# A change to a kernel

A Trainium2 kernel in Tile for eight cores. Each change is traced through the code before it is run; then its result is given, and at the end why.

## The inputs

From the reference program:

~~~python
kernel_name = 'mk_metaformer_d1_conv_nchw512_r2_ff7dfa'
~~~

The reference program's inputs, by name, type and shape, before any split over the cores:

~~~text
x: bfloat16 [4, 256, 32, 32]
L0_conv_gn_gamma: bfloat16 [256]
L0_conv_gn_beta: bfloat16 [256]
L0_conv_qkv_w: bfloat16 [768, 256, 16]
L0_conv_qkv_b: bfloat16 [768]
L0_conv_proj_w: bfloat16 [256, 256, 5]
L0_conv_proj_b: bfloat16 [256]
~~~

## The kernel

This version passes the check below. Parts that the changes do not touch are left out, as marked.

~~~python
from contextlib import ExitStack
from itertools import chain
import concourse.bass as bass
import concourse.tile as tile
from concourse import mybir
from concourse.libnrt import PhysicalAddress, logical_to_physical_core_id, get_dma_mask_from_physical
BF = mybir.dt.bfloat16
F32 = mybir.dt.float32
I32 = mybir.dt.int32
ALU = mybir.AluOpType
ACTF = mybir.ActivationFunctionType
AX = mybir.AxisListType
# ... lines 13 to 25 left out
def _phys(arm, rank):
    base = arm.logical - arm.logical % 8
    return logical_to_physical_core_id(base + rank, arm.node_id_4, trn_type="TRN2")
def _pick(mask, taken, n):
    got = [e for e in range(16) if (mask >> e) & 1 and not (taken >> e) & 1][:n]
    assert len(got) == n
    return sum(1 << e for e in got)
def kernel(tc, ins, outs):
# ... lines 34 to 42 left out
    V, S, P, T, Y = nc.vector, nc.scalar, nc.gpsimd, nc.tensor, nc.sync
    xf = x4[:, :, :, :].rearrange("b c h w -> b c (h w)")
    with (
        tc.sbuf_pool(name="const", bufs=1) as cp,
        tc.sbuf_pool(name="wts", bufs=1) as wp,
        tc.sbuf_pool(name="work", bufs=2) as kp,
        tc.sbuf_pool(name="shared", bufs=1) as sp,
        tc.psum_pool(name="ps", bufs=1) as pp,
    ):
        S.preload_act_table_set("natural_log_exp_and_others")
        x_sb = []
        for b in range(2):
            xt = cp.tile([128, 2, 1024], BF, name=f"x{b}")
            x_sb.append(xt)
        def load_x(b):
            for ct in range(2):
                Y.dma_start(out=x_sb[b][:, ct, :], in_=xf[b, ct * 128:(ct + 1) * 128, :])
        load_x(0)
        wn = wp.tile([128, 256, 16], BF, name="wn")
        for ch in range(2):
            Y.dma_start(out=wn[:, ch * 128:(ch + 1) * 128, :], in_=qkv_w[0:128, ch * 128:(ch + 1) * 128, :])
        gb = cp.tile([128, 2, 2], BF, name="gb")
        Y.dma_start(out=gb[:, 0, :], in_=gam[:].rearrange("(t p) -> p t", p=128))
        Y.dma_start(out=gb[:, 1, :], in_=bet[:].rearrange("(t p) -> p t", p=128))
        wvn = wp.tile([128, 128, 16], BF, name="wvn")
        for ct in range(2):
            Y.dma_start(out=wvn[ct * 64:(ct + 1) * 64, :, :], in_=qkv_w[128:192, ct * 128:(ct + 1) * 128, :])
        load_x(1)
        qb16 = cp.tile([128, 2], BF, name="qb16")
        P.memset(qb16[:], 0.0)
        Y.dma_start(out=qb16[:, 0:1], in_=qkv_b[0:128].rearrange("(p o) -> p o", o=1))
        Y.dma_start(out=qb16[0:64, 1:2], in_=qkv_b[128:192].rearrange("(p o) -> p o", o=1))
        pn = wp.tile([128, 2, 256, 5], BF, name="pn")
        for ot in range(2):
            Y.dma_start(out=pn[:, ot], in_=pw_d[ot * 128:(ot + 1) * 128, :, :])
        pb16 = cp.tile([128, 256], BF, name="pb16")
# ... lines 79 to 88 stand in the diff
        P.memset(gind[:], 1.0)
        P.affine_select(out=gind[:], in_=gind[:], compare_op=ALU.is_ge, fill=0.0, base=0,
                        pattern=[[-8, 16]], channel_multiplier=1)
        P.affine_select(out=gind[:], in_=gind[:], compare_op=ALU.is_ge, fill=0.0, base=7,
                        pattern=[[8, 16]], channel_multiplier=-1)
        eps_t = cp.tile([128, 2], F32, name="eps_t")
        P.memset(eps_t[:, 0:1], 1e-5)
        P.memset(eps_t[:, 1:2], 1e-6)
        ident = cp.tile([128, 128], BF, name="ident")
        P.memset(ident[:], 0.0)
        P.affine_select(out=ident[:], in_=ident[:], compare_op=ALU.not_equal, fill=1.0, base=0,
                        pattern=[[-1, 128]], channel_multiplier=1)
        eights = cp.tile([128, 32], BF, name="eights")
        P.memset(eights[:], 8.0)
        co_t = []
        for b in range(2):
            c = cp.tile([128, 8, 6], BF, name=f"co{b}")
            P.memset(c[:, :, 4], 0.0)
            co_t.append(c)
        exp_g = cp.tile([32, 256], F32, name="exp_g")
        P.memset(exp_g[:], 1.0)
        P.affine_select(out=exp_g[:], in_=exp_g[:], compare_op=ALU.is_ge, fill=0.0, base=0,
                        pattern=[[1, 256]], channel_multiplier=-8)
        P.affine_select(out=exp_g[:], in_=exp_g[:], compare_op=ALU.is_ge, fill=0.0, base=7,
                        pattern=[[-1, 256]], channel_multiplier=8)
        Z, QK, KZ, VT, HB = [], [], [], [], []
        for b in range(2):
            z = cp.tile([128, 4, 2, L], BF, name=f"z{b}")
            P.memset(z[:, :, :, 0:2], 0.0)
            P.memset(z[:, :, :, 257:260], 0.0)
            Z.append(z)
        gbf = cp.tile([128, 2, 2], F32, name="gbf")
        qbf = cp.tile([128, 2], F32, name="qbf")
# ... lines 122 to 128 stand in the diff
            qk = cp.tile([128, 1024], BF, name=f"qk{b}")
            kz = cp.tile([128, 1024], BF, name=f"kz{b}")
            QK.append(qk)
# ... lines 132 to 149 stand in the diff
        P.affine_select(out=iab[:, 1], in_=iab[:, 1], compare_op=ALU.not_equal, fill=1.0, base=-64,
                        pattern=[[-1, 64]], channel_multiplier=1)
        ci = cp.tile([128, 5, 16], I32, name="ci")
        P.iota(ci[:, 0], pattern=[[-255, 16]], base=4096, channel_multiplier=0)
        P.iota(ci[:, 1], pattern=[[-240, 16]], base=4096, channel_multiplier=0)
        P.iota(ci[:, 2], pattern=[[-255, 16]], base=4096, channel_multiplier=0)
# ... lines 156 to 162 stand in the diff
        P.memset(mask[:, 1:2], 240)
        P.memset(mask[:, 2:3], 15)
        P.tensor_copy(out=gbf[:], in_=gb[:])
        def clear():
# ... lines 167 to 174 stand in the diff
        def wq_tr(ct, b1):
            ps = pp.tile([128, 8, 128], BF, name="wtr", tag="cv", bufs=4)
            for b0 in range(2):
                for j in range(4):
                    k = 4 * j + 2 * b1 + b0
                    T.transpose(ps[:, b0 * 4 + j, :], wn[:, ct * 128:(ct + 1) * 128, k], ident[:])
            return ps
        def wq_ev(ct, b1, ps, eng):
            dst = wqk[:, ct, 6 * b1:6 * b1 + 3:2].rearrange("p i j o -> p i (j o)")
            sv = ps[:].rearrange("p (i j) o -> p i (j o)", i=2)
            if eng is S:
                S.copy(out=dst, in_=sv)
            else:
                V.tensor_copy(out=dst, in_=sv)
        def wq_comb(ct):
            w = wqk[:, ct].rearrange("p i j o -> p i (j o)")
            V.tensor_tensor(out=w[:, 1:8:6], in0=w[:, 0:7:6], in1=w[:, 2:9:6], op=ALU.add)
            V.tensor_tensor(out=w[:, 4], in0=w[:, 1], in1=w[:, 7], op=ALU.add)
        def wq_comb_p(ct, o, a, c, E=P):
            w = wqk[:, ct].rearrange("p i j o -> p i (j o)")
            E.tensor_tensor(out=w[:, o], in0=w[:, a], in1=w[:, c], op=ALU.add)
        def weights_v():
            for b1 in range(2):
                ps = pp.tile([128, 8, 128], BF, name="wvt", tag="s", bufs=2)
                for b0 in range(2):
                    for sl in range(4):
                        j = (sl // 2) + 2 * (sl % 2)
                        k = 4 * j + 2 * b1 + b0
                        T.transpose(ps[:, b0 * 4 + sl, :], wvn[:, :, k], ident[:])
                for b0 in range(2):
                    i = 6 * b1 + 2 * b0
                    dst = wv[:, :, i].rearrange("p t j (h o) -> p t (j h) o", h=2)
                    sv = ps[:, b0 * 4:b0 * 4 + 4].rearrange("p s (t o) -> p t s o", t=2)
                    S.copy(out=dst, in_=sv)
                yield
            for ct in range(2):
                w = wv[:, ct].rearrange("p i j o -> p i (j o)")
                V.tensor_tensor(out=w[:, 1:8:6], in0=w[:, 0:7:6], in1=w[:, 2:9:6], op=ALU.add)
                V.tensor_tensor(out=w[:, 3:6], in0=w[:, 0:3], in1=w[:, 6:9], op=ALU.add)
        def weights_p():
            for ct in range(2):
                for k0 in (0, 4):
                    ks = list(range(k0, min(k0 + 4, 5)))
                    ps = pp.tile([128, 8, 128], BF, name="wpt", tag="s", bufs=2)
                    for i, k in enumerate(ks):
                        for ot in range(2):
                            T.transpose(ps[:, i * 2 + ot, :], pn[:, ot, ct * 128:(ct + 1) * 128, k], ident[:])
                    n = len(ks)
                    S.copy(out=pT[:, ct, k0:k0 + n, :].rearrange("p k o -> p (k o)"),
                           in_=ps[:, 0:2 * n].rearrange("p a o -> p (a o)"))
                    yield
        def norm(b):
            xs = x_sb[b]
            xsq = kp.tile([128, 2, 1024], BF, name="xsq", tag="xsq", bufs=2)
            for ct in range(2):
                if b == 1 and ct == 1:
                    yield 0
                    S.activation(out=xsq[:, ct], in_=xs[:, ct], func=ACTF.Square)
                else:
                    E = V if b == 0 else P
                    E.tensor_tensor(out=xsq[:, ct], in0=xs[:, ct], in1=xs[:, ct], op=ALU.mult)
            yield 0
            pss = pp.tile([128, 2, 8], F32, name="pss", tag="av", bufs=1)
            for q, sr in ((0, xs), (1, xsq)):
                for j in range(8):
                    for ct in range(2):
                        T.matmul(pss[:, q, j:j + 1], lhsT=sr[:, ct, j * 128:(j + 1) * 128], rhs=ones[:],
                                 start=ct == 0, stop=ct == 1)
            yield 1
            pst = pp.tile([128, 8, 4, 16], F32, name="pst", tag="ptr", bufs=1)
            for q, sr in ((0, xs), (1, xsq)):
                for j in range(8):
                    for ct in range(2):
                        T.matmul(pst[:, j, 2 * q + ct, :], lhsT=sr[:, ct, j * 128:(j + 1) * 128], rhs=gind[:],
                                 start=True, stop=True)
            me = kp.tile([128, 8], F32, name="me", tag="me")
            V.tensor_scalar(out=me[:], in0=pss[:, 0], scalar1=1.0 / 256, scalar2=None, op0=ALU.mult)
            var = kp.tile([128, 8], F32, name="var", tag="var")
            V.scalar_tensor_tensor(out=var[:], in0=pss[:, 0], scalar=-1.0, in1=me[:], op0=ALU.mult, op1=ALU.mult)
            V.tensor_tensor(out=var[:], in0=pss[:, 1], in1=var[:], op=ALU.add)
            r = kp.tile([128, 8], F32, name="r", tag="r")
            S.activation(out=r[:], in_=var[:], func=ACTF.Ln, bias=eps_t[:, 1:2], scale=1.0 / 256)
            S.activation(out=r[:], in_=r[:], func=ACTF.Exp, scale=-0.5)
            gs = kp.tile([128, 8, 4, 16], BF, name="gs", tag="gs")
            S.copy(out=gs[:], in_=pst[:])
            yield 2
            co = co_t[b]
            V.tensor_copy(out=co[:, :, 0], in_=r[:])
            V.scalar_tensor_tensor(out=co[:, :, 2], in0=me[:], scalar=-1.0, in1=r[:], op0=ALU.mult, op1=ALU.mult)
            yield 3
# ... lines 265 to 267 left out
            def pg_mm():
                pg = pp.tile([32, 2], F32, name="pg", tag="av", bufs=1)
                PG.append(pg)
                n = 0
                for j in range(8):
                    for lhsT, c in ((gs[:, j, 0:2, :].rearrange("p t g -> p (t g)"), 0), (eights[:], 2),
                                    (gs[:, j, 2:4, :].rearrange("p t g -> p (t g)"), 4)):
                        T.matmul(pg[:], lhsT=lhsT, rhs=co[:, j, c:c + 2], start=n == 0, stop=n == 23)
                        n += 1
            def uhalf(hf, q):
                sl = slice(hf * 512, hf * 512 + 512)
                V.tensor_tensor(out=u[:, :, sl], in0=(u if q else xs)[:, :, sl],
                                in1=rb[:, q, sl].unsqueeze(1).to_broadcast([128, 2, 512]),
                                op=ALU.add if q else ALU.mult)
            for hf in range(2):
                for q in range(2):
                    prb = pp.tile([128, 512], F32, name="prb", tag="s", bufs=2)
                    for jj in range(4):
                        j = hf * 4 + jj
                        T.matmul(prb[:, jj * 128:(jj + 1) * 128], lhsT=co[:, j, 2 * q:2 * q + 1].to_broadcast([128, 128]),
                                 rhs=ident[:], start=True, stop=True)
                    S.copy(out=rb[:, q, hf * 512:(hf + 1) * 512], in_=prb[:])
                if hf == 0:
                    nmr = kp.tile([128, 8], F32, name="nmr", tag="nmr")
                    V.scalar_tensor_tensor(out=nmr[:], in0=me[:], scalar=-1.0, in1=r[:], op0=ALU.mult, op1=ALU.mult)
                    V.tensor_tensor(out=co[:, :, 5], in0=r[:], in1=r[:], op=ALU.mult)
                    V.tensor_tensor(out=co[:, :, 3], in0=nmr[:], in1=nmr[:], op=ALU.mult)
                    V.scalar_tensor_tensor(out=co[:, :, 1], in0=nmr[:], scalar=2.0, in1=r[:], op0=ALU.mult, op1=ALU.mult)
                    yield 4
                    pg_mm()
                    yield 5
            yield 6
            gm = kp.tile([32, 2], F32, name="gm", tag="gm")
            V.tensor_scalar(out=gm[:], in0=PG[0][:], scalar1=1.0 / 8192, scalar2=None, op0=ALU.mult)
            uhalf(0, 0)
            gv = kp.tile([32, 1], F32, name="gv", tag="gv")
            V.tensor_tensor(out=gv[:], in0=gm[:, 0:1], in1=gm[:, 0:1], op=ALU.mult)
            uhalf(0, 1)
            V.tensor_tensor(out=gv[:], in0=gm[:, 1:2], in1=gv[:], op=ALU.subtract)
            S.activation(out=gv[:], in_=gv[:], func=ACTF.Ln, bias=eps_t[0:32, 0:1])
            S.activation(out=gm[:, 1:2], in_=gv[:], func=ACTF.Exp, scale=-0.5)
            yield 7
            pe = pp.tile([128, 2, 2], F32, name="pe", tag="av", bufs=1)
            for ct in range(2):
                T.matmul(pe[:, ct, :], lhsT=exp_g[:, ct * 128:(ct + 1) * 128], rhs=gm[:], start=True, stop=True)
# ... lines 313 to 320 left out
            for ct in range(2):
                uv = u[:, ct].rearrange("p (n f) -> p f n", f=4)
                na = 2 if b == 0 else 3
                S.activation(out=z[:, 0:na, ct, 2:258], in_=uv[:, 1:1 + na], func=ACTF.Identity,
                             scale=ad[:, 0, ct:ct + 1], bias=ad[:, 1, ct:ct + 1])
# ... lines 326 to 332 left out
        def pre(b):
# ... lines 334 to 339 left out
            def sh(a):
# ... lines 341 to 358 left out
        def conv_qk(b):
            O = {}
            for i0 in (0, 1, 2):
# ... lines 362 to 367 left out
                for n1, (i1, dst) in enumerate(order):
                    i = 3 * i1 + i0
                    n = 0
                    for ct in range(2):
                        for j in range(4):
                            T.matmul(dst, lhsT=wqk[:, ct, i, j, :], rhs=G[b][i][:, ct, j:j + 256],
                                     start=n == 0, stop=n == 7)
                            n += 1
                    if i1 == 1:
                        if i0 == 1:
                            S.activation(out=s1[:], in_=m1[:], func=ACTF.Identity, bias=qbf[:, 0:1])
                        else:
                            S.copy(out=s1[:], in_=m1[:])
                    if n1 != 2:
                        yield
                o = kp.tile([128, 2, 256], F32, name=f"o{i0}", tag=f"o{i0}", bufs=1)
                V.tensor_tensor(out=o[:], in0=mA[:], in1=s1[:].unsqueeze(1).to_broadcast([128, 2, 256]), op=ALU.add)
                O[i0] = o
                if i0 != 0:
                    a0 = i0 - 1
                    for half, dstt, E in ((0, QK[b], V), (1, KZ[b], V)):
                        ps = slice(half * 64, half * 64 + 64)
                        dv = dstt[0:64, :].rearrange("p (n a c) -> p c a n", a=2, c=2)[:, a0]
                        E.tensor_tensor(out=dv, in0=O[2 * a0][ps], in1=O[1][ps], op=ALU.add)
                yield
        VAB = {}
        def conv_v(b):
# ... lines 395 to 397 left out
            for i0 in (1, 0, 2):
                mt = {}
                for i1 in (1, 0, 2):
                    i = 3 * i1 + i0
                    mt[i1] = pp.tile([128, NV], F32, name=f"mv{i1}", tag="cv", bufs=4)
                    n = 0
                    for ct in range(2):
                        for j in range(2):
                            T.matmul(mt[i1][:], lhsT=wv[:, ct, i, j, :], rhs=G[b][i][:, ct, j:j + NV],
                                     start=n == 0, stop=n == 3)
                            n += 1
                    if i1 == 1:
                        s1 = kp.tile([128, NV], F32, name="s1v", tag="s1", bufs=2)
                        o = kp.tile([128, 2, NV], F32, name=f"ov{i0}", tag=f"o{i0}", bufs=1)
                        O[i0] = o
                        if i0 == 1:
                            S.activation(out=s1[:], in_=mt[1][:], func=ACTF.Identity, bias=qbf[:, 1:2])
                        else:
                            S.copy(out=s1[:], in_=mt[1][:])
                    else:
                        V.tensor_tensor(out=o[:, i1 // 2], in0=mt[i1][:], in1=s1[:], op=ALU.add)
                    if i1 != 2:
                        yield
                if i0 != 1:
                    a0 = 0 if i0 == 0 else 1
                    dv = vab[:].rearrange("p (n a c) -> p c a n", a=2, c=2)[:, a0]
                    V.tensor_tensor(out=dv, in0=o[:], in1=O[1][:], op=ALU.add)
                yield
        SQ = {}
        def squares(b, a0):
# ... lines 428 to 430 left out
            for q, a in ((0, QK[b]), (1, KZ[b])):
                o = SQ[b][:, q].rearrange("p (n a c) -> p c a n", a=2, c=2)[:, a0]
                i = a[:].rearrange("p (n a c) -> p c a n", a=2, c=2)[:, a0]
                if a0 == 0:
                    P.tensor_tensor(out=o, in0=i, in1=i, op=ALU.mult)
                else:
                    S.activation(out=o, in_=i, func=ACTF.Square)
        mxn = cp.tile([128, 2, 2], BF, name="mxn")
        flag = cp.tile([1, 1], I32, name="flag")
        def bound1(b):
            pn2 = pp.tile([128, 2, 8], F32, name="pn2", tag="av", bufs=1)
            for q in range(2):
                for j in range(8):
                    T.matmul(pn2[:, q, j:j + 1], lhsT=SQ[b][:, q, j * 128:(j + 1) * 128], rhs=ones[:],
                             start=True, stop=True)
            V.tensor_reduce(out=mxn[:, b], in_=pn2[:], axis=AX.X, op=ALU.max)
        def bound2():
            pr = pp.tile([1, 4, 128], F32, name="pr", tag="av", bufs=1)
            for i in range(4):
                T.matmul(pr[:, i, :], lhsT=mxn[:, i // 2, i % 2:i % 2 + 1], rhs=ident[:], start=True, stop=True)
# ... lines 451 to 453 left out
            V.tensor_tensor(out=m2[:], in0=m4[:, :, 0], in1=m4[:, :, 1], op=ALU.mult)
            m1 = kp.tile([1, 1], F32, name="mm", tag="mm")
            V.tensor_tensor(out=m1[:], in0=m2[:, 0:1], in1=m2[:, 1:2], op=ALU.max)
            V.tensor_scalar(out=flag[:], in0=m1[:], scalar1=SAFE, scalar2=None, op0=ALU.is_gt)
        def true_max():
            f = nc.values_load(flag[0:1, 0:1], engines=[PEE, DVEE], min_val=0, max_val=1,
                               skip_runtime_bounds_check_because="a comparison writes 0 or 1")
            with tc.If(f > 0):
                for b in range(2):
                    mh = kp.tile([128, 8, 2], F32, name="mh", tag="mh", bufs=1)
                    for t in range(8):
                        for h in range(2):
                            ps = pp.tile([128, 512], F32, name="fs", tag="s", bufs=2)
                            T.matmul(ps[:], lhsT=QK[b][:, t * 128:(t + 1) * 128], rhs=KZ[b][:, h * 512:(h + 1) * 512],
                                     start=True, stop=True)
                            V.tensor_reduce(out=mh[:, t, h:h + 1], in_=ps[:], axis=AX.X, op=ALU.max)
                    mb = kp.tile([128, 8], BF, name="mb", tag="mb", bufs=1)
                    V.tensor_reduce(out=mb[:], in_=mh[:], axis=AX.X, op=ALU.max)
                    for h in range(2):
                        pm = pp.tile([128, 512], F32, name="pm", tag="s", bufs=2)
                        for t in range(4):
                            V.tensor_copy(out=lsel[:, 64:65], in_=mb[:, h * 4 + t:h * 4 + t + 1])
                            T.matmul(pm[:, t * 128:(t + 1) * 128], lhsT=lsel[:], rhs=ident[:], start=True, stop=True)
                        V.tensor_scalar(out=QK[b][64:65, h * 512:(h + 1) * 512], in0=pm[64:65, :], scalar1=-1.0,
                                        scalar2=None, op0=ALU.mult)
        def vtrans(b):
            pv = pp.tile([128, 8, 64], F32, name="pv", tag="ptr", bufs=1)
            for s in range(8):
                T.matmul(pv[:, s, :], lhsT=VAB[b][:, s * 128:s * 128 + 128], rhs=iab[:, 0], start=True, stop=False)
                T.matmul(pv[:, s, :], lhsT=VAB[b][:, s * 128 + 8:s * 128 + 136], rhs=iab[:, 1], start=False, stop=True)
            V.tensor_copy(out=VT[b][:, :, 0:64], in_=pv[:])
        PT = {}
        def scores(b, hf):
            pt = kp.tile([128, 8, 512], BF, name="pt", tag="pt", bufs=3)
            PT[b, hf] = pt
            for s in range(8):
                ps = pp.tile([128, 512], F32, name="sc", tag="s", bufs=2)
                T.matmul(ps[:], lhsT=KZ[b][:, s * 128:(s + 1) * 128], rhs=QK[b][:, hf * 512:(hf + 1) * 512],
                         start=True, stop=True)
                S.activation(out=pt[:, s, :], in_=ps[:], func=ACTF.Exp, scale=0.125)
                yield
        def attend(b, hf):
            pt = PT[b, hf]
            pa = pp.tile([128, 4, 65], F32, name="pa", tag="av", bufs=1)
            for t in range(4):
                for s in range(8):
                    T.matmul(pa[:, t, :], lhsT=pt[:, s, t * 128:(t + 1) * 128], rhs=VT[b][:, s, :],
                             start=s == 0, stop=s == 7)
                if t < 3:
                    yield
            rec = kp.tile([128, 4], F32, name="rec", tag="rec")
            V.reciprocal(out=rec[:], in_=pa[:, :, 64])
            ht = kp.tile([128, 4, 64], BF, name="ht", tag="ht")
            V.tensor_tensor(out=ht[:], in0=pa[:, :, 0:64], in1=rec[:].unsqueeze(2).to_broadcast([128, 4, 64]),
                            op=ALU.mult)
            yield
# ... lines 510 to 525 stand in the diff
                V.bn_aggr(out=rr[:, tt, 0:2], in_=bs[:])
            S.activation(out=rr[:, :, 2], in_=rr[:, :, 1], func=ACTF.Ln, bias=eps_t[:, 1:2])
            S.activation(out=rr[:, :, 2], in_=rr[:, :, 2], func=ACTF.Exp, scale=-0.5)
            yield
            V.scalar_tensor_tensor(out=rr[:, :, 3], in0=rr[:, :, 0], scalar=-1.0, in1=rr[:, :, 2],
                                   op0=ALU.mult, op1=ALU.mult)
            V.tensor_scalar(out=rr[:, :, 2], in0=rr[:, :, 2], scalar1=1.0, scalar2=None, op0=ALU.add)
            for tt in range(2):
                V.tensor_scalar(out=res[:, tt], in0=px[:, tt], scalar1=rr[:, tt, 2:3], scalar2=rr[:, tt, 3:4],
                                op0=ALU.mult, op1=ALU.add)
                P.tensor_tensor(out=res[:, tt], in0=res[:, tt], in1=pbf[:], op=ALU.add)
            yield
            hl = kp.tile([128, 2, 2, 256], BF, name="hl", tag="hl")
            RES[b] = hl
            V.tensor_copy(out=hl[:, 0], in_=res[:])
# ... lines 541 to 681 stand in the diff
            def step(g, n=1):
                for _ in range(n):
                    next(g, None)
            def warm(n):
                w = pp.tile([128, 512], F32, name="warm", tag="cv", bufs=4)
                for i in range(n):
                    T.matmul(w[:], lhsT=ident[:], rhs=x_sb[0][:, 0, 0:512], start=True, stop=True)
            n0, n1 = norm(0), norm(1)
            p0, p1 = pre(0), pre(1)
            with tc.manual_schedule(engines={PEE, DVEE, ACTE, POOL}):
# ... lines 692 to 699 left out
                wq_ev(0, 1, w01, S)
# ... lines 701 to 705 left out
                run(n0)
                wq_ev(1, 0, w10, V)
                wq_ev(1, 1, w11, S)
# ... lines 709 to 711 left out
                warm(4)
# ... lines 713 to 720 left out
            with tc.manual_schedule(engines={PEE}), ExitStack() as stack:
                wvg = weights_v()
                c0, c1 = conv_qk(0), conv_qk(1)
                step(c0)
                step(n1, 3)
                run(p0)
                wq_comb_p(0, 5, 2, 8, V)
                wq_comb_p(1, 5, 2, 8, V)
                step(c0, 2)
# ... lines 730 to 737 stand in the diff
                run(c0)
                run(p1)
                wpg = weights_p()
                r0, r1 = resid(0), resid(1)
                squares(0, 0)
                squares(0, 1)
                step(c1)
                step(wvg)
                step(c1)
                step(wvg)
                step(c1)
                step(wvg)
                step(wpg)
                step(c1)
                step(wpg)
                step(c1)
                run(wpg)
                step(c1)
                squares(1, 0)
                step(c1, 2)
                run(c1)
                squares(1, 1)
                bound1(0)
                v0, v1 = conv_v(0), conv_v(1)
                step(v0, 5)
                bound1(1)
# ... lines 764 to 778 stand in the diff
                step(bg)
                step(a0, 2)
                step(bg)
                vtrans(1)
                step(bg)
                run(a0)
                step(bg)
                step(a1, 2)
                step(bg)
                step(a1, 2)
                step(bg)
                step(r0)
                step(bg)
# ... lines 792 to 838 stand in the diff
~~~

## The check

Each version is built for the chip and then run in the instruction-level simulator with its race detector on. The run must end, and the outputs must be finite and agree with the reference within bounds. A version can fail by a data race, a semaphore race, a deadlock, NaN or inf, wrong values, a read of memory that it has not written, or a refusal by the build. The simulator fills memory that was never written with NaN and refuses most reads of bytes that still belong to an earlier tile. Tile gives a tile its slot at its first write; tiles of one tag take their slots in the order in which the code first writes them, while other ready work may be reordered; a deadlock over slots is found when the kernel is built.

## Change 1, to the kernel above

~~~diff
--- before.py
+++ after.py
@@ -79,10 +79,11 @@
         Y.dma_start(out=pb16[:], in_=pb_d[:].rearrange("(o c) -> o c", o=1).to_broadcast([128, 256]))
         pid = Y.partition_id()
         head = pid % 4
-        xq = cp.tile([128, 2, 2, 256], BF, name="xq")
+        xq = cp.tile([128, 2, 2, 2, 128], BF, name="xq")
         for b in range(2):
             for ct in range(2):
-                Y.dma_start(out=xq[:, ct, b, :], in_=xf[b, ct * 128:(ct + 1) * 128, bass.ds(head * 256, 256)])
+                xv = xf[b, ct * 128:(ct + 1) * 128, :].rearrange("c (h t) -> c h t", h=2)
+                Y.dma_start(out=xq[:, ct, b], in_=xv[:, :, bass.ds(head * 128, 128)])
         ones = cp.tile([128, 1], BF, name="ones")
         P.memset(ones[:], 1.0)
         gind = cp.tile([128, 16], BF, name="gind")
@@ -122,7 +123,7 @@
         iab = cp.tile([128, 2, 64], BF, name="iab")
         code = cp.tile([128, 3, 16], F32, name="code")
         mask = cp.tile([128, 3], I32, name="mask")
-        code2 = cp.tile([128, 2, 24], F32, name="code2")
+        code2 = cp.tile([128, 2, 24], I32, name="code2")
         pbf = cp.tile([128, 256], F32, name="pbf")
         lsel = cp.tile([128, 128], BF, name="lsel")
         for b in range(2):
@@ -132,18 +133,17 @@
             KZ.append(kz)
             vt = cp.tile([128, 8, 65], BF, name=f"vt{b}")
             VT.append(vt)
-            hb = cp.tile([64, 1028], BF, name=f"hb{b}")
-            HB.append(hb)
-        hx = [sp.tile([128, 2, 260], BF, name=f"hx{b}") for b in range(2)]
-        gath = sp.tile([128, 2, 2, 8, 256], BF, name="gath")
-        glate = sp.tile([24, 2, 8, 256], BF, name="glate")
+            HB.append([cp.tile([64, 516], BF, name=f"hb{b}{hf}") for hf in range(2)])
+        hx = [[sp.tile([128, 2, 132], BF, name=f"hx{b}{hf}") for hf in range(2)] for b in range(2)]
+        gath = sp.tile([128, 2, 2, 2, 8, 128], BF, name="gath")
+        glate = sp.tile([24, 2, 2, 8, 128], BF, name="glate")
         for b in range(2):
             P.memset(QK[b][64:128, :].bitcast(I32), 0)
             P.memset(KZ[b][64:128, :].bitcast(I32), 0)
             P.memset(KZ[b][64:65, :].bitcast(I32), 0x3F803F80)
             P.memset(VT[b][:, :, 64:65], 1.0)
-            P.memset(HB[b][:, 0:2], 0.0)
-            P.memset(HB[b][:, 1026:1028], 0.0)
+            P.memset(HB[b][0][:, 0:2], 0.0)
+            P.memset(HB[b][1][:, 514:516], 0.0)
         P.memset(iab[:], 0.0)
         P.affine_select(out=iab[:, 0], in_=iab[:, 0], compare_op=ALU.not_equal, fill=1.0, base=0,
                         pattern=[[-1, 64]], channel_multiplier=1)
@@ -156,7 +156,7 @@
         P.iota(ci[:, 3], pattern=[[1, 16]], base=0, channel_multiplier=0)
         P.iota(ci[:, 4], pattern=[[16, 16]], base=0, channel_multiplier=0)
         P.tensor_copy(out=code[:], in_=ci[:, 0:3])
-        P.memset(code2[:], -1.0)
+        P.memset(code2[:], -1)
         P.tensor_copy(out=code2[:, 0, 0:16], in_=ci[:, 3])
         P.tensor_copy(out=code2[:, 1, 8:24], in_=ci[:, 4])
         P.memset(mask[:, 0:1], 15)
@@ -167,8 +167,8 @@
             P.tensor_copy(out=qbf[:], in_=qb16[:])
             P.tensor_copy(out=pbf[:], in_=pb16[:])
             P.memset(lsel[:], 0.0)
-            P.memset(gath[:].rearrange("p b t r f -> p (b t r f)").bitcast(I32), 0)
-            P.memset(glate[:].rearrange("p b r f -> p (b r f)").bitcast(I32), 0)
+            P.memset(gath[:].rearrange("p b c t r f -> p (b c t r f)").bitcast(I32), 0)
+            P.memset(glate[:].rearrange("p b t r f -> p (b t r f)").bitcast(I32), 0)
         wqk = wp.tile([128, 2, 9, 4, 128], BF, name="wqk")
         wv = wp.tile([128, 2, 9, 2, 128], BF, name="wv")
         pT = wp.tile([128, 2, 5, 256], BF, name="pT")
@@ -510,16 +510,39 @@
             ph = pp.tile([64, 512], BF, name="ph", tag="ptr", bufs=1)
             for t in range(4):
                 T.transpose(ph[:, t * 128:(t + 1) * 128], ht[:, t, :], ident[:])
-            V.tensor_copy(out=HB[b][:, 2 + hf * 512:2 + hf * 512 + 512], in_=ph[:])
+            V.tensor_copy(out=HB[b][hf][:, 2:514], in_=ph[:])
+            if hf == 0:
+                V.tensor_copy(out=HB[b][1][:, 0:2], in_=ph[:, 510:512])
+            elif b == 0:
+                V.tensor_copy(out=HB[b][0][:, 514:516], in_=ph[:, 0:2])
+            yield
+        def extra(b):
+            pe2 = pp.tile([128, 8, 2], F32, name="pe2", tag="ptr", bufs=1)
+            for s in range(8):
+                T.matmul(pe2[:, s, :], lhsT=KZ[b][:, s * 128:(s + 1) * 128], rhs=QK[b][:, 512:514], start=True, stop=True)
+            pt2 = kp.tile([128, 8, 2], BF, name="pt2", tag="pt2", bufs=1)
+            S.activation(out=pt2[:], in_=pe2[:], func=ACTF.Exp, scale=0.125)
+            yield
+            pa2 = pp.tile([2, 65], F32, name="pa2", tag="ptr", bufs=1)
+            for s in range(8):
+                T.matmul(pa2[:], lhsT=pt2[:, s, :], rhs=VT[b][:, s, :], start=s == 0, stop=s == 7)
+            rec2 = kp.tile([2, 1], F32, name="rec2", tag="rec2", bufs=1)
+            V.reciprocal(out=rec2[:], in_=pa2[:, 64:65])
+            ht2 = kp.tile([2, 64], BF, name="ht2", tag="ht2", bufs=1)
+            V.tensor_scalar(out=ht2[:], in0=pa2[:, 0:64], scalar1=rec2[:], scalar2=None, op0=ALU.mult)
+            yield
+            ph2 = pp.tile([64, 2], BF, name="ph2", tag="ptr", bufs=1)
+            T.transpose(ph2[:], ht2[:], ident[0:2, 0:2])
+            V.tensor_copy(out=HB[b][0][:, 514:516], in_=ph2[:])
             yield
         RES = {}
         def resid(b):
             res = kp.tile([128, 2, 256], F32, name="res", tag="res", bufs=1)
             rr = kp.tile([128, 2, 4], F32, name="rr", tag="rr")
-            px = pp.tile([128, 2, 256], BF, name="px", tag="ptr", bufs=1)
+            px = pp.tile([128, 2, 256], BF, name="px", tag="cv", bufs=4)
             for tt in range(2):
                 for ct in range(2):
-                    T.transpose(px[:, tt, ct * 128:(ct + 1) * 128], xq[:, ct, b, tt * 128:(tt + 1) * 128], ident[:])
+                    T.transpose(px[:, tt, ct * 128:(ct + 1) * 128], xq[:, ct, b, tt, :], ident[:])
             for tt in range(2):
                 bs = kp.tile([128, 6], F32, name="bs", tag="bs")
                 V.bn_stats(out=bs[:], in_=px[:, tt])
@@ -541,141 +564,157 @@
             V.tensor_tensor(out=hl[:, 1], in0=res[:], in1=hl[:, 0], op=ALU.subtract)
             yield
         PO = {}
-        def proj(b):
-            po = pp.tile([128, 2, 256], F32, name="po", tag="cv", bufs=4)
-            PO[b] = po
-            for tt in range(2):
+        GRP = [(0, (0, 1)), (1, (0,)), (1, (1,))]
+        def proj(g):
+            b, hfs = GRP[g]
+            po = pp.tile([128, len(hfs), 256], F32, name="po", tag="cv", bufs=4)
+            PO[g] = po
+            for tt, hf in enumerate(hfs):
                 for i in range(2):
-                    T.matmul(po[:, tt, :], lhsT=ident[:], rhs=RES[b][:, i, tt, :], start=tt == 0 and i == 0, stop=False,
+                    T.matmul(po[:, tt, :], lhsT=ident[:], rhs=RES[b][:, i, hf, :], start=tt == 0 and i == 0, stop=False,
                              skip_group_check=True)
             yield
-            for tt in range(2):
+            for tt, hf in enumerate(hfs):
                 n = 0
                 for ct in range(2):
                     for k in range(5):
-                        T.matmul(po[:, tt, :], lhsT=hx[b][:, ct, tt * 128 + k:tt * 128 + k + 128], rhs=pT[:, ct, k, :],
+                        T.matmul(po[:, tt, :], lhsT=hx[b][hf][:, ct, k:k + 128], rhs=pT[:, ct, k, :],
                                  start=False, stop=n == 9, skip_group_check=True)
                         n += 1
                     yield
         OG = {}
-        def ffn(b):
-            t = PO[b]
-            bs = kp.tile([128, 2, 6], F32, name="bs2", tag="bs2")
-            mv = kp.tile([128, 2, 2], F32, name="mv2", tag="mv2")
-            rr = kp.tile([128, 2], F32, name="rr2", tag="rr2")
-            for tt in range(2):
+        def ffn(g):
+            b, hfs = GRP[g]
+            N = len(hfs)
+            t = PO[g]
+            def tl(shape, dt, name):
+                return kp.tile(shape, dt, name=name, tag=f"{name}_{N}", bufs=N if N == 1 else 1) if N == 2 else                     kp.tile(shape, dt, name=name, tag=f"{name}_{N}", bufs=2)
+            bs = tl([128, N, 6], F32, "bs2")
+            mv = tl([128, N, 2], F32, "mv2")
+            rr = tl([128, N], F32, "rr2")
+            for tt in range(N):
                 V.bn_stats(out=bs[:, tt], in_=t[:, tt])
-            for tt in range(2):
+            for tt in range(N):
                 V.bn_aggr(out=mv[:, tt], in_=bs[:, tt])
             S.activation(out=rr[:], in_=mv[:, :, 1], func=ACTF.Ln, bias=eps_t[:, 0:1])
             S.activation(out=rr[:], in_=rr[:], func=ACTF.Exp, scale=-0.5)
             yield
-            nr = kp.tile([128, 2, 2], F32, name="nr", tag="nr")
+            nr = tl([128, N, 2], F32, "nr")
+            nn = tl([128, N, 64], F32, "nn")
+            for tt in range(N):
+                V.tensor_scalar(out=nn[:, tt], in0=t[:, tt, 0:64], scalar1=mv[:, tt, 0:1], scalar2=rr[:, tt:tt + 1],
+                                op0=ALU.subtract, op1=ALU.mult)
             V.scalar_tensor_tensor(out=nr[:, :, 1], in0=mv[:, :, 0], scalar=-1.0, in1=rr[:], op0=ALU.mult, op1=ALU.mult)
             V.tensor_scalar(out=nr[:, :, 0], in0=rr[:], scalar1=1.0, scalar2=None, op0=ALU.add)
-            nn = kp.tile([128, 2, 88], F32, name="nn", tag="nn")
-            for tt in range(2):
-                V.tensor_scalar(out=nn[:, tt], in0=t[:, tt, 0:88], scalar1=mv[:, tt, 0:1], scalar2=rr[:, tt:tt + 1],
-                                op0=ALU.subtract, op1=ALU.mult)
-            hp = kp.tile([128, 2, 4], F32, name="hp", tag="hp")
-            fl = kp.tile([128, 2, 2], F32, name="fl", tag="fl")
-            P.tensor_scalar(out=hp[:, :, 0:1], in0=nn[:, :, 0:1], scalar1=0.5, scalar2=None, op0=ALU.is_gt)
+            hp = tl([128, N, 4], I32, "hp")
+            fl = tl([128, N, 2], I32, "fl")
+            P.tensor_scalar(out=hp[:, :, 0:1], in0=nn[:, :, 0:1], scalar1=0.5, scalar2=15.0, op0=ALU.is_gt, op1=ALU.mult)
             P.tensor_scalar(out=hp[:, :, 1:3], in0=nn[:, :, 39:41], scalar1=0.5, scalar2=None, op0=ALU.is_gt)
             P.tensor_tensor(out=fl[:, :, 0], in0=hp[:, :, 0], in1=hp[:, :, 1], op=ALU.mult)
             P.tensor_tensor(out=hp[:, :, 3], in0=hp[:, :, 0], in1=fl[:, :, 0], op=ALU.subtract)
             P.tensor_tensor(out=fl[:, :, 1], in0=hp[:, :, 3], in1=hp[:, :, 2], op=ALU.mult)
             P.tensor_tensor(out=hp[:, :, 3], in0=fl[:, :, 0], in1=fl[:, :, 1], op=ALU.add)
-            P.tensor_scalar(out=hp[:, :, 3], in0=hp[:, :, 3], scalar1=-1024.0, scalar2=1024.0, op0=ALU.mult, op1=ALU.add)
-            c2 = kp.tile([128, 2, 48], F32, name="c2", tag="c2")
-            P.tensor_tensor(out=c2[:], in0=hp[:, :, 3:4].to_broadcast([128, 2, 48]),
-                            in1=code2[:].rearrange("p q i -> p (q i)").unsqueeze(1).to_broadcast([128, 2, 48]), op=ALU.add)
-            hm = kp.tile([128, 2, 3, 16], F32, name="hm", tag="hm")
+            P.tensor_scalar(out=hp[:, :, 3], in0=hp[:, :, 3], scalar1=-64, scalar2=960, op0=ALU.mult, op1=ALU.add)
+            c2 = tl([128, N, 48], I32, "c2")
+            P.tensor_tensor(out=c2[:], in0=hp[:, :, 3:4].to_broadcast([128, N, 48]),
+                            in1=code2[:].rearrange("p q i -> p (q i)").unsqueeze(1).to_broadcast([128, N, 48]), op=ALU.add)
+            hm = tl([128, N, 3, 16], F32, "hm")
             for w in range(3):
-                V.scalar_tensor_tensor(out=hm[:, :, w], in0=nn[:, :, 32 + 8 * w:48 + 8 * w], scalar=0.5,
-                                       in1=code[:, w].unsqueeze(1).to_broadcast([128, 2, 16]),
+                V.scalar_tensor_tensor(out=hm[:, :, w], in0=nn[:, :, 32 + 8 * w:48 + 8 * w] if w < 2 else nn[:, :, 48:64],
+                                       scalar=0.5, in1=code[:, w].unsqueeze(1).to_broadcast([128, N, 16]),
                                        op0=ALU.is_gt, op1=ALU.mult)
-            ix = kp.tile([128, 2, 3], I32, name="ix", tag="ix")
+            ix = tl([128, N, 3], I32, "ix")
             V.tensor_reduce(out=ix[:], in_=hm[:], axis=AX.X, op=ALU.max)
-            V.tensor_tensor(out=ix[:], in0=ix[:], in1=mask[:].unsqueeze(1).to_broadcast([128, 2, 3]), op=ALU.bitwise_and)
-            sh = kp.tile([128, 2, 3], I32, name="sh", tag="sh")
+            rg = tl([128, N, 24], F32, "rg")
+            for tt in range(N):
+                V.tensor_scalar(out=rg[:, tt], in0=t[:, tt, 64:88], scalar1=nr[:, tt, 0:1], scalar2=nr[:, tt, 1:2],
+                                op0=ALU.mult, op1=ALU.add)
+            sh = tl([128, N, 3], I32, "sh")
             V.tensor_tensor(out=sh[:, :, 0], in0=ix[:, :, 0], in1=ix[:, :, 1], op=ALU.bitwise_or)
-            V.tensor_tensor(out=sh[:, :, 1:3], in0=fl[:], in1=ix[:, :, 2:3].to_broadcast([128, 2, 2]), op=ALU.mult)
-            rg = kp.tile([128, 2, 24], F32, name="rg", tag="rg")
-            V.tensor_tensor(out=rg[:], in0=t[:, :, 64:88], in1=nn[:, :, 64:88], op=ALU.add)
+            V.tensor_tensor(out=sh[:, :, 1:3], in0=fl[:], in1=ix[:, :, 2:3].to_broadcast([128, N, 2]), op=ALU.bitwise_and)
             V.tensor_tensor(out=sh[:, :, 0], in0=sh[:, :, 0], in1=sh[:, :, 1], op=ALU.logical_shift_left)
             V.scalar_tensor_tensor(out=sh[:, :, 0], in0=sh[:, :, 0], scalar=255, in1=sh[:, :, 2],
                                    op0=ALU.bitwise_and, op1=ALU.logical_shift_right)
-            ri = kp.tile([128, 2, 2], I32, name="ri", tag="ri")
-            V.tensor_tensor(out=ri[:], in0=sh[:, :, 0:1].to_broadcast([128, 2, 2]),
-                            in1=mask[:, 0:2].unsqueeze(1).to_broadcast([128, 2, 2]), op=ALU.bitwise_and)
-            eq = kp.tile([128, 2, 2, 24], F32, name="eq", tag="eq")
+            ri = tl([128, N, 2], I32, "ri")
+            V.tensor_tensor(out=ri[:], in0=sh[:, :, 0:1].to_broadcast([128, N, 2]),
+                            in1=mask[:, 0:2].unsqueeze(1).to_broadcast([128, N, 2]), op=ALU.bitwise_and)
+            eq = tl([128, N, 2, 24], F32, "eq")
             V.tensor_tensor(out=eq[:], in0=c2[:].rearrange("p t (q i) -> p t q i", q=2),
-                            in1=ri[:].unsqueeze(3).to_broadcast([128, 2, 2, 24]), op=ALU.is_equal)
+                            in1=ri[:].unsqueeze(3).to_broadcast([128, N, 2, 24]), op=ALU.is_equal)
             V.scalar_tensor_tensor(out=rg[:], in0=eq[:, :, 0], scalar=2.0, in1=rg[:], op0=ALU.mult, op1=ALU.add)
-            o24 = kp.tile([128, 2, 24], BF, name="o24", tag="o24")
+            o24 = tl([128, N, 24], BF, "o24")
             V.scalar_tensor_tensor(out=o24[:], in0=eq[:, :, 1], scalar=2.0, in1=rg[:], op0=ALU.mult, op1=ALU.add)
-            o16 = kp.tile([128, 2, 256], BF, name="o16", tag="o16")
-            for tt in range(2):
+            o16 = tl([128, N, 256], BF, "o16")
+            for tt in range(N):
                 S.activation(out=o16[:, tt], in_=t[:, tt], func=ACTF.Identity, scale=nr[:, tt, 0:1],
                              bias=nr[:, tt, 1:2])
-            og = kp.tile([128, 2, 256], BF, name="og", tag="og")
-            ol = kp.tile([24, 256], BF, name="ol", tag="ol")
-            OG[b] = og, ol
-            pf = pp.tile([128, 2, 256], BF, name="pf", tag="ptr", bufs=1)
+            og = tl([128, 2, N, 128], BF, "og")
+            ol = tl([24, N, 128], BF, "ol")
+            OG[g] = og, ol
+            pf = pp.tile([128, 2, N, 128], BF, name="pf", tag="ptr", bufs=1)
             for ct in range(2):
-                for tt in range(2):
-                    T.transpose(pf[:, ct, tt * 128:(tt + 1) * 128], o16[:, tt, ct * 128:(ct + 1) * 128], ident[:])
+                for tt in range(N):
+                    T.transpose(pf[:, ct, tt], o16[:, tt, ct * 128:(ct + 1) * 128], ident[:])
             S.copy(out=og[:], in_=pf[:])
             yield
-            pl = pp.tile([24, 256], BF, name="pl", tag="av", bufs=1)
-            for tt in range(2):
-                T.transpose(pl[:, tt * 128:(tt + 1) * 128], o24[:, tt], ident[:])
+            pl = pp.tile([24, N, 128], BF, name="pl", tag="av", bufs=1)
+            for tt in range(N):
+                T.transpose(pl[:, tt], o24[:, tt], ident[:])
             V.tensor_copy(out=ol[:], in_=pl[:])
             yield
         if True:
-            def send_h(b):
+            def send_h(g):
+                b, hfs = GRP[g]
                 for arm in tc.SwitchCoreId([POOL]):
                     r = arm.logical % 8
                     h = r % 4
                     ps = _phys(arm, r)
                     tr, taken = [], 0
-                    for d in range(4):
-                        pd = _phys(arm, r - h + d)
-                        m = _pick(get_dma_mask_from_physical(ps, pd), taken, 4)
-                        taken |= m
-                        pa = PhysicalAddress.from_phys(pd, node_id=arm.node_id_4)
-                        dst = hx[b][(h % 2) * 64:(h % 2) * 64 + 64, h // 2, :]
-                        tr.append(bass.RemoteDMATransfer(
-                            dma_engine_mask=m, src=HB[b][:, d * 256:d * 256 + 260],
-                            dst=bass.Dst(dst, rid=pa.rid, pnc=pa.pnc, write_sem=cc.sems[b].sem)))
+                    for hf in hfs:
+                        for d in range(4):
+                            pd = _phys(arm, r - h + d)
+                            m = _pick(get_dma_mask_from_physical(ps, pd), taken, 4 // len(hfs))
+                            taken |= m
+                            pa = PhysicalAddress.from_phys(pd, node_id=arm.node_id_4)
+                            dst = hx[b][hf][(h % 2) * 64:(h % 2) * 64 + 64, h // 2, :]
+                            tr.append(bass.RemoteDMATransfer(
+                                dma_engine_mask=m, src=HB[b][hf][:, d * 128:d * 128 + 132],
+                                dst=bass.Dst(dst, rid=pa.rid, pnc=pa.pnc, write_sem=cc.sems[g].sem)))
                     cc.remote_dma_fused(tr)
-                cc.wait_inc(cc.sems[b], 16, acquire=[hx[b][:]])
-            def send_o(b, late):
-                sem = cc.sems[2 + 2 * b + late]
-                src = OG[b][late][:]
+                cc.wait_inc(cc.sems[g], 16, acquire=[hx[b][hf][:] for hf in hfs])
+            def send_o(g, late):
+                b, hfs = GRP[g]
+                sem = cc.sems[3 + 2 * g + late]
+                og = OG[g][late]
                 for arm in tc.SwitchCoreId([POOL]):
                     r = arm.logical % 8
                     ps, pd = _phys(arm, r), _phys(arm, 0)
                     m = get_dma_mask_from_physical(ps, pd)
                     pa = PhysicalAddress.from_phys(pd, node_id=arm.node_id_4)
                     if late:
-                        parts = [(m, src, glate[:, b, r, :])]
+                        parts = [(og[:, tt], glate[:, b, hf, r, :]) for tt, hf in enumerate(hfs)]
                     else:
-                        m0 = _pick(m, 0, bin(m).count("1") // 2)
-                        parts = [(m0, src[:, 0], gath[:, b, 0, r, :]), (m & ~m0, src[:, 1], gath[:, b, 1, r, :])]
-                    cc.remote_dma_fused([bass.RemoteDMATransfer(
-                        dma_engine_mask=mm, src=sr,
-                        dst=bass.Dst(dst, rid=pa.rid, pnc=pa.pnc, write_sem=sem.sem)) for mm, sr, dst in parts])
+                        parts = [(og[:, ct, tt], gath[:, b, ct, hf, r, :]) for ct in range(2) for tt, hf in enumerate(hfs)]
+                    tr, taken = [], 0
+                    for sr, dst in parts:
+                        mm = _pick(m, taken, bin(m).count("1") // len(parts))
+                        taken |= mm
+                        tr.append(bass.RemoteDMATransfer(
+                            dma_engine_mask=mm, src=sr,
+                            dst=bass.Dst(dst, rid=pa.rid, pnc=pa.pnc, write_sem=sem.sem)))
+                    cc.remote_dma_fused(tr)
                     if r == 0:
                         tot = sum(bin(get_dma_mask_from_physical(_phys(arm, s), pd)).count("1") for s in range(8))
-                        cc.wait_inc(sem, tot, acquire=[glate[:, b] if late else gath[:, b]])
-            def store(b, c0, c1, eng):
-                ov = out.rearrange("(a b) c h w -> b c a (h w)", a=2)[b, c0:c1]
-                if (c0, c1) == (64, 88):
-                    sv = glate[:, b]
-                else:
-                    sv = gath[c0 % 128:(c1 - 1) % 128 + 1, b, c0 // 128]
-                eng.dma_start(out=ov, in_=sv.rearrange("p (a q) f -> p a (q f)", a=2))
+                        cc.wait_inc(sem, tot, acquire=[(glate[:, b, hf] if late else gath[:, b, :, hf]) for hf in hfs])
+            def store(g, c0, c1, eng):
+                b, hfs = GRP[g]
+                for hf in hfs:
+                    ov = out.rearrange("(a b) c h w -> b c a (h w)", a=2)[b, c0:c1, :, hf * 512:hf * 512 + 512]
+                    if (c0, c1) == (64, 88):
+                        sv = glate[:, b, hf]
+                    else:
+                        sv = gath[c0 % 128:(c1 - 1) % 128 + 1, b, c0 // 128, hf]
+                    eng.dma_start(out=ov, in_=sv.rearrange("p (a q) f -> p a (q f)", a=2))
             def run(g):
                 for _ in g:
                     pass
@@ -730,8 +769,8 @@
                 step(n1, 2)
                 step(c0, 2)
                 step(n1)
-                cc = stack.enter_context(tc.collective(replica_groups=[list(range(8))], sems=6,
-                                                       shared_outs=[hx[0][:], hx[1][:], gath[:], glate[:]]))
+                cc = stack.enter_context(tc.collective(replica_groups=[list(range(8))], sems=9,
+                                                       shared_outs=[t[:] for t in (*hx[0], *hx[1], gath, glate)]))
                 step(c0)
                 run(n1)
                 step(p1, 3)
@@ -764,15 +803,16 @@
                 step(v0)
                 bound2()
                 run(v0)
+                step(v1, 2)
                 vtrans(0)
-                step(v1)
                 true_max()
                 bg = chain(scores(0, 0), scores(0, 1), scores(1, 0), scores(1, 1))
                 a0, a1, a2, a3 = attend(0, 0), attend(0, 1), attend(1, 0), attend(1, 1)
-                f0, f1 = ffn(0), ffn(1)
-                q0, q1 = proj(0), proj(1)
+                ex = extra(1)
+                f0, f1, f2 = ffn(0), ffn(1), ffn(2)
+                q0, q1, q2 = proj(0), proj(1), proj(2)
                 step(bg, 2)
-                for i in range(8):
+                for i in range(7):
                     step(v1)
                     step(bg, 1 + i % 2)
                 step(a0, 2)
@@ -792,47 +832,60 @@
                 run(a1)
                 send_h(0)
                 run(r0)
-                step(bg, 2)
+                step(bg, 4)
                 step(r1)
+                step(ex)
                 run(r1)
                 step(q0)
+                step(bg)
+                step(ex)
                 for i in range(4):
                     step(bg)
                     step(a2)
+                run(ex)
                 step(bg)
                 step(q0, 1)
                 step(bg)
                 run(a2)
+                send_h(1)
                 step(q0, 1)
                 step(bg)
-                step(q0, 2)
-                step(bg)
-                step(q0, 2)
-                step(bg)
-                step(q0, 2)
+                step(q0, 1)
+                step(bg)
+                step(q0, 1)
+                run(q0)
                 run(bg)
-                run(q0)
+                step(q1)
                 step(a3, 4)
+                step(f0)
                 run(a3)
-                send_h(1)
-                step(f0)
-                step(q1)
-                warm(5)
+                send_h(2)
+                run(q1)
+                step(q2)
                 step(f0)
                 send_o(0, 0)
-                run(f0)
-                send_o(0, 1)
-                run(q1)
-                step(f1)
                 store(0, 128, 256, Y)
                 store(0, 0, 64, Y)
                 store(0, 88, 128, Y)
+                run(f0)
+                send_o(0, 1)
                 store(0, 64, 88, Y)
                 step(f1)
+                run(q2)
+                step(f1)
                 send_o(1, 0)
-                run(f1)
-                send_o(1, 1)
                 store(1, 128, 256, Y)
                 store(1, 0, 64, Y)
                 store(1, 88, 128, Y)
-                store(1, 64, 88, S)
+                run(f1)
+                send_o(1, 1)
+                store(1, 64, 88, Y)
+                step(f2)
+                step(f2)
+                send_o(2, 0)
+                store(2, 128, 256, Y)
+                store(2, 0, 64, Y)
+                store(2, 88, 128, S)
+                run(f2)
+                send_o(2, 1)
+                store(2, 64, 88, S)
~~~

### Trace

1. The hunks in order.
 - `xq` becomes [128,2,2,2,128], loaded through a "(h t)" view.
 - `code2` becomes I32.
 - `HB[b]` becomes two [64,516] tiles and `hx[b]` two [128,2,132] tiles. `gath` and `glate` gain a half axis, and `clear()` follows.
 - `attend` writes `HB[b][hf]` and the two-column halos.
 - `extra(b)` is new, on tag `ptr`. The `px` tile moves from `ptr` to `cv`.
 - `proj`, `ffn`, `send_h`, `send_o` and `store` take a group from `GRP`.
 - `sems` goes from 6 to 9.
 - The PE order is redrawn.

2. Token layout. Does `xq` match the rest? `xv` is [128,2,512], and `bass.ds(head * 128, 128)` gives tokens hf*512+head*128..+127. The destination `xq[:, ct, b]` is [128,2,128], so shapes agree. `send_h` sends `HB[b][hf][:, d * 128:d * 128 + 132]`. Column 0 is token hf*512-2, so destination d gets its 128 tokens with two each side; d=3 ends at 516, the tile's end. `store` writes columns hf*512..+511 from [p,2,(4*128)], with q as the head. All three use the same token map.

3. Is every HB column written before a send?
 - (0,0): 0:2 by memset, 2:514 by a0, 514:516 by a1 (`elif b == 0`).
 - (0,1): 0:2 by a0 (`ph[:, 510:512]`), 2:514 by a1, 514:516 by memset. `send_h(0)` follows `run(a1)`.
 - (1,0): 0:2 by memset, 2:514 by a2, 514:516 by `extra(1)`. `run(ex)` and `run(a2)` precede `send_h(1)`.
 - (1,1): 0:2 by a2, the rest by a3 and memset; `send_h(2)` follows `run(a3)`.
 After `send_h(1)`, a3 with b=1 does not write `HB[1][0]`. No gap remains.

4. `extra(1)` should give tokens 512 and 513. `pe2[:, s, :]` is K-tile s against `QK[b][:, 512:514]`, with the same exp and scale 0.125. `pa2` [2,65] sums over eight s, with `start` only at s=0. Column 64 is the denominator, because VT column 64 is 1.0. `ht2` [2,64] is transposed with a 2x2 identity into `ph2` [64,2], two bf16 elements filling one aligned word. The Trainium skill's PSUM page says a narrow PE transpose writes two-byte slots in pairs, so the even count is harmless. VT[1] comes from `vtrans(1)`, traced earlier.

5. Tag `ptr`, one slot: could PE order lock it? After the two `pst` tiles of `norm`, the order is pv(0), pv(1), ph(a0), ph(a1), pe2, pa2, ph2, ph(a2), ph(a3), pf0, pf1, pf2. The pv(1)/ph(a0) pair is separated by a V copy. pe2 is freed by the exp that pa2 also needs; pa2 is freed by `ht2`, which ph2 needs. `run(ex)` precedes `run(a2)`, so no second live tile is demanded.

6. Tag `cv`, four slots: after v1 come px0, px1, po0, po1, po2. The fifth takes the slot of px0, whose last reader is the V `res` operation feeding the po0 matmuls. This closes in PE order. Tag `av` runs pa(a2), pa(a3), pl0, pl1, pl2; pa(a3) is read out in the `step(a3, 4)` part.

7. Score counts, now that the loop is 7. Before it 2; the loop adds 1,2,1,2,1,2,1 = 10, giving 12. a0 needs 8. Then 13, 14, 15, and 16 just before `step(a1, 2)`, which needs exactly 16. Then 17, 18, 19 through `run(a1)`, `step(bg, 4)` gives 23, and one more gives 24 before the loop. In that loop a2 needs 24 and finds 25. Then 28, 29, 30, 31, 32 before a3, which needs 32. The fourth `pt` tile takes its slot at step 25, after `run(a0)`.

8. v1 steps: 2+7=9, and `conv_v` yields three times for each of three i0, so the last vab write is done before `vtrans(1)`. Across `true_max`, the If uses `s`.

9. Semaphores. `send_h(0)`: 4 d * 2 hf * 2 engines = 16 per sender, and a destination gets 4 heads * 2 hf * 2 = 16. `send_h(1)` and `send_h(2)`: 4 heads * 4 = 16. `send_o` uses 3+2g+late, at most 8, within `sems=9`, and no index is shared. In `send_o(0,0)` each of four parts takes count//4 engines while `tot` adds full counts. A count not divisible by four would starve the wait. The mask function is not printed; `_pick` in `send_h` needs four per destination from sixteen, which fits counts of 4, 8 or 16. This stays an open risk.

10. Cross-core cycle? Each core issues a send before its `wait_inc`, and its three h sends depend on local attention and earlier h receipts. Only core 0 waits in `send_o`, and other cores' output sends do not need core 0 afterwards. No cycle.

11. `proj`: for g0 `start` is set once in the bank, at tt=0 and i=0. For tt=1 the bits are clear, so the first write overwrites and the next adds. g1 and g2 have their own banks. `hx` matmuls follow the acquire in `wait_inc`.

12. Integer `ffn`. `hp0` is 15 or 0, `hp1` and `hp2` are 1 or 0. `fl0` and `fl1` are 15 or 0, their sum is 15 or 0, and *-64+960 gives 0 or 960. Then c2 reaches 959 at least when disabled, above any `ri` (at most 240), and -1 never matches. The removed mask: code 0 is 4096-255i = 256(16-i)+i, low byte i; code 1 has low byte 16j. OR, then a left shift of at most 15, stays below 2^28, and `& 255` drops the high bits, so the result is unchanged. `fl & ix2` yields i or 0, as the product did.

13. `rg` = t*(1+r) - mean*r, equal to t plus the normalized value. `nn` of 64 columns covers 0, 39:41 and 32:64. P touches only SBUF tiles here. Tags with suffix `_2` have one slot and `_1` two; f1 and f2 are two tiles. Their space sums to the former double buffers, apart from padding.

14. `store` on cores other than 0 reads memset zeros; on core 0 each half has its own acquire. `gath[:, b, ct, hf, r, :]` and the store slice agree.

15. Weighing: no fault follows from the printed lines. The riskiest new access is the halo `HB[1][0][:, 514:516]`, closed by `run(ex)` before `send_h(1)`. Unclosed are the engine counts in `send_o` and SBUF headroom. The forecast is a pass.

Verdict before the run: it passes the check (chance of passing: 76 in 100).

### Result

The version passed the check.

## Why change 1 passed

A near version read memory that it had not written, or went out of bounds:

~~~text
concourse.bass_interp.WorkerFailure: Worker process crashed during simulation: 1 (exit code 1), 8 (exit code 1)
Worker 1 raised RuntimeError: Attempt to read data for sbuf tensor pt_1363 (id: 120) accessed memory that's uninitialized
(The other workers' errors are in this exception's `raised`, and on stderr.)
~~~

From that version to this one:

~~~diff
--- before.py
+++ after.py
@@ -833,5 +833,5 @@
                 send_h(0)
                 run(r0)
-                step(bg, 2)
+                step(bg, 4)
                 step(r1)
                 step(ex)
~~~

The place most easily broken is the count of score steps before `step(a2)`. `attend` reads `pt[:, s, ...]` for all eight s on its first step, so `attend(1, 0)` needs 24 steps of `bg`. This change cuts the loop to `range(7)`, which costs two steps (i=7 gave two).

Recounted: 2 + 10 = 12, then seven single steps up to `run(a1)` give 19. `step(bg, 4)` makes 23, the new `step(bg)` after `step(q0)` 24, and the one in the four-trip loop 25 before the first `step(a2)`.

The near version has `step(bg, 2)`: 21, 22, 23. Step 23 writes s=6 of `scores(1, 0)`, so `pt[:, 7, :]` is unwritten when a2 reads it. That tile is the third of `bufs=3`, in a fresh slot, hence "accessed memory that's uninitialized" on a `pt` tile. The message does not name the reading instruction, but in the printed code only `attend` reads `pt` tiles, and of its four calls only a2 runs short of steps: in the near version a0 still finds 12 of 8, a1 16 of 16, and a3 follows `run(bg)`. The kernel before the change had 14 + 7 + 2 + 1 = 24, exactly enough.

The deciding rule, from the code and the message: generator order fixes which write is issued before a read, and a read issued earlier than its write cannot wait for it.

On a chip. No chip run of this version is shown, and a pass in the simulator leaves that open.

The trace in hindsight. Step 7 decided it: its counts 12, 19, 23, 24, 25 and 32 all recount correctly, although step 15 ranks the halo as riskiest.

Step 10 is loose in "waits in `send_o`": `wait_inc` by default holds no engine and merely declares a count that later users of `acquire=` buffers wait for. Its "earlier h receipts" holds through PE order: the first `hx[0]` matmuls of q0 stand before `run(a2)`, and the rest before a3, so `send_h(1)` and `send_h(2)` come after the first receipt, although their `HB` sources are written only locally. `send_h(0)` depends on no receipt, so there is no cycle.

Step 4's "traced earlier" does not hold of the trace itself, where `vtrans(1)` comes up only afterwards, in step 5 (as pv(1)) and step 8; in issue order it does precede `extra(1)`.

Step 9 guessed at engine counts from unprinted lines. Since announced counts are waited for at kernel end, the pass settles that none starved here in the simulator. The SBUF headroom doubt is settled by the build. Step 13's space sum is not exact, since `nn` also shrinks from 88 to 64 columns.

To carry over. When a change shortens or moves a loop that advances a generator of tile writes, recount its steps up to each reader, and check that the last slice read has been written in issue order.
